# Start-up reordering of layer 0: split constant and weight loads, earlier first hidden stage, and a later schedule for the nodes outside the groups

A Trainium2 kernel in Tile, reviewed for correctness before it was run.

## The reference

~~~python
import numpy as np
import jax
import jax.numpy as jnp
def _softmax(x, axis=-1):
    return jax.nn.softmax(x, axis=axis)
def _gelu(x):
    return jax.nn.gelu(x, approximate=True)
def _silu(x):
    return jax.nn.silu(x)
def _sigmoid(x):
    return jax.nn.sigmoid(x)
def _layernorm(x, axis=-1, eps=1e-5):
    m = jnp.mean(x, axis=axis, keepdims=True)
    v = jnp.var(x, axis=axis, keepdims=True)
    return (x - m) / jnp.sqrt(v + eps)
def _scatter_add(tgt, idx, src, axis=0):
    return tgt.at[idx].add(src)
def _segment_sum(src, seg, n):
    return jax.ops.segment_sum(src, seg, n)
kernel_name = 'mk_adj_resnorm_d4_adj_256_8a2271'
def setup_inputs(seed: int = 0):
    np.random.seed(seed)
    _w = jnp.asarray
    def _rec_inputs():
        import jax
        import jax.numpy as jnp
        _gk = jax.random.key(seed)
        x = -8.015e-05 + 0.9999 * jax.random.normal(jax.random.fold_in(_gk, 1), (128, 64, 256), jnp.float32)
        _a = jax.random.bernoulli(jax.random.fold_in(_gk, 2), 0.0625, (128, 64, 64))
        _a = jnp.logical_or(_a, jnp.swapaxes(_a, -1, -2))
        _a = jnp.logical_or(_a, jnp.eye(64, dtype=bool))
        _af = _a.astype(jnp.float32)
        _af = _af * jax.random.uniform(jax.random.fold_in(_gk, 3), (128, 64, 64), jnp.float32, 0.05, 0.999837)
        adj = _af
        _nm = jnp.ones((128, 64), dtype=bool)
        nodemask = jnp.where(_nm, 1.0, 0.0).astype(jnp.float32)
        return x, adj, nodemask
    x, adj, nodemask = _rec_inputs()
    def _L0_gnn_setup():
        import jax, jax.numpy as jnp
        import numpy as np
        GROUPS = [list(range(25)), [0, 1, 2, 3, 4, 5, 6, 7, 8], [0, 9, 10, 11, 12, 13, 14], [6, 7, 8, 12, 13, 14], [3, 4, 5, 9, 10, 11]]
        B, N, D_IN, D_HID = (8192, 25, 256, 512)
        def _graph_conv(x, adj, W, b):
            n = adj.shape[-1]
            A = adj + jnp.eye(n, dtype=adj.dtype)
            deg = jnp.sum(A, axis=-1)
            deg_safe = jnp.where(deg == 0, 1.0, deg)
            dinv = jnp.where(deg == 0, 0.0, deg_safe ** (-0.5))
            norm_adj = dinv[:, :, None] * A * dinv[:, None, :]
            support = jnp.einsum('bnd,de->bne', x, W)
            out = jnp.einsum('bnm,bme->bne', norm_adj, support) + b
            return jax.nn.relu(out)
        key = jax.random.key(seed)
        ks = jax.random.split(key, 7)
        s1 = float(np.sqrt(6.0 / (D_IN + D_HID)))
        s2 = float(np.sqrt(6.0 / (D_HID + D_IN)))
        return {'x': jax.random.normal(ks[0], (B, N, D_IN), dtype=jnp.float32), 'adj': jax.random.uniform(ks[1], (B, N, N), dtype=jnp.float32), 'W1': jax.random.uniform(ks[2], (5, D_IN, D_HID), jnp.float32, -s1, s1), 'b1': jnp.zeros((5, D_HID), dtype=jnp.float32), 'W2': jax.random.uniform(ks[3], (5, D_HID, D_IN), jnp.float32, -s2, s2), 'b2': jnp.zeros((5, D_IN), dtype=jnp.float32), 'fusion_w': jnp.ones((5,), dtype=jnp.float32)}
    _L0_gnn_all = _L0_gnn_setup()
    _L0_gnn_in = {k: v for k, v in _L0_gnn_all.items() if k in ('W1', 'b1', 'W2', 'b2', 'fusion_w', )}
    del _L0_gnn_all
    def _L1_gnn_setup():
        import jax, jax.numpy as jnp
        import numpy as np
        B, N, F_IN, F_OUT = (8, 2048, 256, 256)
        key = jax.random.key(seed)
        k1, k2, k3, k4 = jax.random.split(key, 4)
        x = jax.random.normal(k1, (B, N, F_IN), dtype=jnp.float32)
        adj = jax.random.uniform(k2, (B, N, N), dtype=jnp.float32)
        W = jax.random.normal(k3, (F_IN, F_OUT), dtype=jnp.float32) * (1.0 / np.sqrt(F_IN))
        b = jax.random.normal(k4, (F_OUT,), dtype=jnp.float32)
        return {'x': x, 'adj': adj, 'W': W, 'b': b}
    _L1_gnn_all = _L1_gnn_setup()
    _L1_gnn_in = {k: v for k, v in _L1_gnn_all.items() if k in ('W', 'b', )}
    del _L1_gnn_all
    def _L2_gnn_setup():
        import jax, jax.numpy as jnp
        import numpy as np
        K = 4
        EPS = 1e-09
        LEAKY_SLOPE = 0.2
        key = jax.random.key(seed)
        k1, k2, k3, k4, k5 = jax.random.split(key, 5)
        B, N, IN, OUT = (8, 2048, 256, 256)
        h = jax.random.normal(k1, (B, N, IN), dtype=jnp.float32)
        adj = jax.random.uniform(k2, (B, N, N), dtype=jnp.float32)
        W = jax.random.normal(k3, (OUT, IN), dtype=jnp.float32) * 0.05
        conv_w = jax.random.normal(k4, (K,), dtype=jnp.float32)
        conv_b = jax.random.normal(k5, (1,), dtype=jnp.float32)
        return {'h': h, 'adj': adj, 'W': W, 'conv_w': conv_w, 'conv_b': conv_b}
    _L2_gnn_all = _L2_gnn_setup()
    _L2_gnn_in = {k: v for k, v in _L2_gnn_all.items() if k in ('W', 'conv_w', 'conv_b', )}
    del _L2_gnn_all
    def _L3_gnn_setup():
        import jax, jax.numpy as jnp
        import numpy as np
        B, N, D, C, L = (64, 512, 256, 256, 5)
        EDGE_P = 0.02
        def _gru_cell(m, h, w_ih, w_hh, b_ih, b_hh):
            gi = m @ w_ih.T + b_ih
            gh = h @ w_hh.T + b_hh
            i_r, i_z, i_n = jnp.split(gi, 3, axis=-1)
            h_r, h_z, h_n = jnp.split(gh, 3, axis=-1)
            r = jax.nn.sigmoid(i_r + h_r)
            z = jax.nn.sigmoid(i_z + h_z)
            n = jnp.tanh(i_n + r * h_n)
            return (1.0 - z) * n + z * h
        key = jax.random.key(seed)
        ks = jax.random.split(key, 8)
        x = jax.random.normal(ks[0], (B, N, D), dtype=jnp.float32)
        adj = (jax.random.uniform(ks[1], (B, N, N)) < EDGE_P).astype(jnp.float32)
        mask = jnp.ones((B, N), dtype=jnp.float32)
        s = 1.0 / np.sqrt(C).astype(np.float32)
        weight = jax.random.uniform(ks[2], (L, C, C), minval=-s, maxval=s, dtype=jnp.float32)
        w_ih = jax.random.uniform(ks[3], (3 * C, C), minval=-s, maxval=s, dtype=jnp.float32)
        w_hh = jax.random.uniform(ks[4], (3 * C, C), minval=-s, maxval=s, dtype=jnp.float32)
        b_ih = jax.random.uniform(ks[5], (3 * C,), minval=-s, maxval=s, dtype=jnp.float32)
        b_hh = jax.random.uniform(ks[6], (3 * C,), minval=-s, maxval=s, dtype=jnp.float32)
        return dict(x=x, adj=adj, mask=mask, weight=weight, w_ih=w_ih, w_hh=w_hh, b_ih=b_ih, b_hh=b_hh)
    _L3_gnn_all = _L3_gnn_setup()
    _L3_gnn_in = {k: v for k, v in _L3_gnn_all.items() if k in ('weight', 'w_ih', 'w_hh', 'b_ih', 'b_hh', )}
    del _L3_gnn_all
    return {
        "x": x,
        "adj": adj,
        "nodemask": nodemask,
        "L0_gnn_W1": _L0_gnn_in["W1"],
        "L0_gnn_b1": _L0_gnn_in["b1"],
        "L0_gnn_W2": _L0_gnn_in["W2"],
        "L0_gnn_b2": _L0_gnn_in["b2"],
        "L0_gnn_fusion_w": _L0_gnn_in["fusion_w"],
        "L1_gnn_W": _L1_gnn_in["W"],
        "L1_gnn_b": _L1_gnn_in["b"],
        "L2_gnn_W": _L2_gnn_in["W"],
        "L2_gnn_conv_w": _L2_gnn_in["conv_w"],
        "L2_gnn_conv_b": _L2_gnn_in["conv_b"],
        "L3_gnn_weight": _L3_gnn_in["weight"],
        "L3_gnn_w_ih": _L3_gnn_in["w_ih"],
        "L3_gnn_w_hh": _L3_gnn_in["w_hh"],
        "L3_gnn_b_ih": _L3_gnn_in["b_ih"],
        "L3_gnn_b_hh": _L3_gnn_in["b_hh"],
    }
def reference(x, adj, nodemask, L0_gnn_W1, L0_gnn_b1, L0_gnn_W2, L0_gnn_b2, L0_gnn_fusion_w, L1_gnn_W, L1_gnn_b, L2_gnn_W, L2_gnn_conv_w, L2_gnn_conv_b, L3_gnn_weight, L3_gnn_w_ih, L3_gnn_w_hh, L3_gnn_b_ih, L3_gnn_b_hh):
    import jax
    import jax.numpy as jnp
    def _L0_gnn_ref(x, adj, W1, b1, W2, b2, fusion_w):
        import jax, jax.numpy as jnp
        import numpy as np
        GROUPS = [list(range(25)), [0, 1, 2, 3, 4, 5, 6, 7, 8], [0, 9, 10, 11, 12, 13, 14], [6, 7, 8, 12, 13, 14], [3, 4, 5, 9, 10, 11]]
        B, N, D_IN, D_HID = (8192, 25, 256, 512)
        def _graph_conv(x, adj, W, b):
            n = adj.shape[-1]
            A = adj + jnp.eye(n, dtype=adj.dtype)
            deg = jnp.sum(A, axis=-1)
            deg_safe = jnp.where(deg == 0, 1.0, deg)
            dinv = jnp.where(deg == 0, 0.0, deg_safe ** (-0.5))
            norm_adj = dinv[:, :, None] * A * dinv[:, None, :]
            support = jnp.einsum('bnd,de->bne', x, W)
            out = jnp.einsum('bnm,bme->bne', norm_adj, support) + b
            return jax.nn.relu(out)
        norm_w = jax.nn.softmax(fusion_w)
        fused = jnp.zeros_like(x)
        for g, idx_list in enumerate(GROUPS):
            idx = jnp.asarray(idx_list)
            x_g = x[:, idx, :]
            adj_g = adj[:, idx][:, :, idx]
            h = _graph_conv(x_g, adj_g, W1[g], b1[g])
            out_g = _graph_conv(h, adj_g, W2[g], b2[g])
            fused = fused.at[:, idx, :].add(norm_w[g] * out_g)
        return fused
    def _L1_gnn_ref(x, adj, W, b):
        import jax, jax.numpy as jnp
        import numpy as np
        B, N, F_IN, F_OUT = (8, 2048, 256, 256)
        n = adj.shape[-1]
        adj = adj + jnp.eye(n, dtype=adj.dtype)[None, :, :]
        deg = adj.sum(axis=-1)
        deg_inv_sqrt = deg ** (-0.5)
        deg_inv_sqrt = jnp.where(jnp.isinf(deg_inv_sqrt), 0.0, deg_inv_sqrt)
        adj_norm = deg_inv_sqrt[:, :, None] * adj * deg_inv_sqrt[:, None, :]
        h = jnp.einsum('bnf,fo->bno', x, W)
        out = jnp.einsum('bnm,bmo->bno', adj_norm, h)
        return out + b
    def _L2_gnn_ref(h, adj, W, conv_w, conv_b):
        import jax, jax.numpy as jnp
        import numpy as np
        K = 4
        EPS = 1e-09
        LEAKY_SLOPE = 0.2
        h_trans = jnp.einsum('bni,oi->bno', h, W)
        row_sum = adj.sum(axis=2, keepdims=True) + EPS
        adj_norm = adj / row_sum
        curr = h_trans
        out = conv_w[0] * curr
        for k in range(1, K):
            curr = jnp.einsum('bnm,bmo->bno', adj_norm, curr)
            out = out + conv_w[k] * curr
        out = out + conv_b[0]
        return jnp.where(out >= 0, out, LEAKY_SLOPE * out)
    def _L3_gnn_ref(x, adj, mask, weight, w_ih, w_hh, b_ih, b_hh):
        import jax, jax.numpy as jnp
        import numpy as np
        B, N, D, C, L = (64, 512, 256, 256, 5)
        EDGE_P = 0.02
        def _gru_cell(m, h, w_ih, w_hh, b_ih, b_hh):
            gi = m @ w_ih.T + b_ih
            gh = h @ w_hh.T + b_hh
            i_r, i_z, i_n = jnp.split(gi, 3, axis=-1)
            h_r, h_z, h_n = jnp.split(gh, 3, axis=-1)
            r = jax.nn.sigmoid(i_r + h_r)
            z = jax.nn.sigmoid(i_z + h_z)
            n = jnp.tanh(i_n + r * h_n)
            return (1.0 - z) * n + z * h
        A = (adj != 0).astype(x.dtype)
        h = x
        for l in range(weight.shape[0]):
            m = jnp.einsum('bnd,de->bne', h, weight[l])
            agg = jnp.einsum('bij,bid->bjd', A, m)
            h = _gru_cell(agg, h, w_ih, w_hh, b_ih, b_hh)
        return h * mask[..., None]
    x = _layernorm(x + _L0_gnn_ref(x, adj, L0_gnn_W1, L0_gnn_b1, L0_gnn_W2, L0_gnn_b2, L0_gnn_fusion_w), axis=-1)
    x = _layernorm(x + _L1_gnn_ref(x, adj, L1_gnn_W, L1_gnn_b), axis=-1)
    x = _layernorm(x + _L2_gnn_ref(x, adj, L2_gnn_W, L2_gnn_conv_w, L2_gnn_conv_b), axis=-1)
    x = _layernorm(x + _L3_gnn_ref(x, adj, nodemask, L3_gnn_weight, L3_gnn_w_ih, L3_gnn_w_hh, L3_gnn_b_ih, L3_gnn_b_hh), axis=-1)
    return x
~~~

## The kernel before

This version passed the check below.

~~~python
from contextlib import ExitStack, nullcontext
import numpy as np
import concourse.bass as bass
import concourse.tile as tile
from concourse import mybir
from concourse._compat import with_exitstack
F32 = mybir.dt.float32
AF = mybir.ActivationFunctionType
ALU = mybir.AluOpType
AX = mybir.AxisListType
PSUM = bass.MemoryType.PSUM
B, N, D, HID, L = 128, 64, 256, 512, 5
NG, NJ = 5, 25
GROUPS = [
    list(range(25)),
    [0, 1, 2, 3, 4, 5, 6, 7, 8],
    [0, 9, 10, 11, 12, 13, 14],
    [6, 7, 8, 12, 13, 14],
    [3, 4, 5, 9, 10, 11],
]
CB = 8
H = CB * N // 2
NCH = B // CB
NP = CB // 2
NE = 15
RUNS = [[(0, 25)], [(0, 9)], [(0, 1), (9, 6)], [(6, 3), (12, 3)], [(3, 3), (9, 3)]]
PER = [5, 14, 16, 21, 21]
TR = max(n * len(g) for n, g in zip(PER, GROUPS))
def kind(g, nb):
    return min(g, 3) + (g > 2 and nb < PER[g])
class Unit:
    def __init__(self, g, first):
        self.g, self.n = g, len(GROUPS[g])
        self.tiles = [(b, min(PER[g], B - b)) for b in range(first, min(B, first + 4 * PER[g]), PER[g])]
        self.rows = [nb * self.n for _, nb in self.tiles]
        self.off = [sum(self.rows[:t]) for t in range(len(self.tiles))]
        self.cols = sum(self.rows)
        self.b0, self.nb = first, sum(nb for _, nb in self.tiles)
        self.same, t = [], 0
        while t < len(self.tiles):
            nb = self.tiles[t][1]
            u = t + sum(m == nb for _, m in self.tiles[t:])
            self.same.append((slice(t, u), nb, nb * self.n, kind(g, nb)))
            t = u
UNITS = [Unit(g, b) for g in (1, 2, 3, 4, 0) for b in range(0, B, 4 * PER[g])]
NU = len(UNITS)
XP = 40
EPS_LN = 1e-5
@with_exitstack
def gnn_stack(
    ctx: ExitStack,
    tc: tile.TileContext,
    x: bass.AP,
    adj: bass.AP,
    maskT: bass.AP,
    w1: bass.AP,
    b1T: bass.AP,
    w2: bass.AP,
    b2: bass.AP,
    fusion_w: bass.AP,
    l1w: bass.AP,
    l1b: bass.AP,
    l2wT: bass.AP,
    conv_w: bass.AP,
    conv_b: bass.AP,
    wlT: bass.AP,
    wihT: bass.AP,
    whhT: bass.AP,
    bihT: bass.AP,
    bhhT: bass.AP,
    c_ident: bass.AP,
    c_pair: bass.AP,
    c_block0: bass.AP,
    c_eye0: bass.AP,
    out: bass.AP,
):
    nc = tc.nc
    wp = ctx.enter_context(tc.tile_pool(name="wp", bufs=1))
    small = ctx.enter_context(tc.tile_pool(name="small", bufs=4))
    keep = ctx.enter_context(tc.tile_pool(name="keep", bufs=1))
    pg = ctx.enter_context(tc.tile_pool(name="pg", bufs=5, space=PSUM))
    pt = ctx.enter_context(tc.tile_pool(name="pt", bufs=3, space=PSUM))
    dram = ctx.enter_context(tc.tile_pool(name="dram", bufs=1, space=bass.MemoryType.DRAM))
    def const(src, shape, name, eng=None, pool=wp):
        t = pool.tile(shape, F32, name=name)
        (eng or nc.sync).dma_start(t, src)
        return t
    def spread(src, n, name, pool=wp, eng=None):
        return const(bass.AP(tensor=src.tensor, offset=src.offset, ap=[[0, 128], [1, n]]), [128, n], name, eng, pool)
    powers, evictions = [], []
    def inv_sqrt(v, n, p, name):
        z = small.tile([p, n], F32, name=name + "z")
        nc.vector.tensor_scalar(z, v, 0.0, None, op0=ALU.is_equal)
        s = small.tile([p, n], F32, name=name + "s")
        nc.vector.tensor_add(s, v, z)
        r = small.tile([p, n], F32, name=name + "r")
        powers.append(nc.gpsimd.tensor_tensor(r, s, mhalf[:p, :n], ALU.pow))
        o = small.tile([p, n], F32, name=name + "o")
        nc.vector.scalar_tensor_tensor(o, v, 0.0, r, op0=ALU.not_equal, op1=ALU.mult)
        return o
    def norm_stats(y, by="v", n=NP, r=128):
        by = (by * n)[:n]
        st = small.tile([128, NP, 6], F32, name="st")
        mv = small.tile([128, NP, 2], F32, name="mv")
        for p in range(n):
            nc.vector.bn_stats(st[:r, p, :], y[:r, p, :])
            nc.vector.bn_aggr(mv[:r, p, :], st[:r, p, :])
        ve = small.tile([128, NP], F32, name="ve")
        nc.vector.tensor_scalar(ve[:r, :n], mv[:r, :n, 1], EPS_LN, None, op0=ALU.add)
        rs = small.tile([128, NP], F32, name="rs")
        nc.gpsimd.tensor_tensor(rs[:r, :n], ve[:r, :n], mhalf[:r, :n], ALU.pow)
        nb = None
        if "a" in by:
            nb = small.tile([128, NP], F32, name="nb")
            nc.vector.scalar_tensor_tensor(nb[:r, :n], mv[:r, :n, 0], -1.0, rs[:r, :n], op0=ALU.mult, op1=ALU.mult)
        return mv, rs, nb
    def norm_apply(y, mv, rs, nb, by="v", n=NP, r=128):
        by = (by * n)[:n]
        for p in range(n):
            v = y[:r, p, :]
            if by[p] == "a":
                nc.scalar.activation(v, v, AF.Identity, bias=nb[:r, p : p + 1], scale=rs[:r, p : p + 1])
            else:
                e = nc.vector if by[p] == "v" else nc.gpsimd
                e.tensor_scalar(v, v, mv[:r, p, 0:1], rs[:r, p : p + 1], op0=ALU.subtract, op1=ALU.mult)
    def layernorm(y, by="v", n=NP, r=128):
        norm_apply(y, *norm_stats(y, by, n, r), by, n, r)
    def interleave(*gens):
        gens = list(gens)
        while gens:
            for g in list(gens):
                try:
                    next(g)
                except StopIteration:
                    gens.remove(g)
    av = adj.rearrange("(c p two) n m -> c (two n) p m", p=NP, two=2)
    ov = out.rearrange("(c p two) n d -> c (two n) p d", p=NP, two=2)
    mhalf = wp.tile([128, NP], F32, name="mhalf")
    nc.vector.memset(mhalf, -0.5)
    xa = [dram.tile([min(XP, B - b), NJ, D], F32, name=f"xa{b}") for b in range(0, B, XP)]
    xb = dram.tile([B, N - NJ, D], F32, name="xb")
    taken = [0]
    def psum(name):
        return pt.tile([128, 512], F32, tag="pt", name=name)
    def psum0(name):
        taken[0] += 1
        if taken[0] % 8 < 5:
            return pg.tile([128, 512], F32, tag="pg", name=name)
        return psum(name)
    def load_adj(c):
        a64 = keep.tile([128, NP, N], F32, name="a64", bufs=2)
        nc.sync.dma_start(a64, av[c])
        adjs[c] = a64
    def load_x(c):
        xt = keep.tile([128, NP, D], F32, name="xt", bufs=5)
        b = c * CB
        for two in range(2):
            for o, m, v in ((0, NJ, xa[b // XP][b % XP : b % XP + CB]), (NJ, N - NJ, xb[b : b + CB])):
                nc.sync.dma_start(
                    xt[two * N + o : two * N + o + m], v.rearrange("(p two) n d -> two n p d", two=2)[two]
                )
        xts[c] = xt
    def gather(src, m, name, pool=keep, tag="ag", bufs=1):
        a = pool.tile([128, 2, NP * 128], F32, tag=tag, name=name, bufs=bufs)
        for k in range(2):
            p = psum("pa")
            for q in range(NP):
                nc.tensor.matmul(
                    p[:, q * 128 : (q + 1) * 128], src[:, q, k * 128 : (k + 1) * 128], m[:, q, :], start=True, stop=True
                )
            nc.scalar.copy(a[:, k, :], p)
        return a
    adjs, xts = {}, {}
    state = {}
    def mid(c):
        a64 = adjs.pop(c)
        Ab = keep.tile([128, NP, 128], F32, name="Ab", bufs=1)
        nc.vector.tensor_mul(
            Ab.rearrange("p q (b m) -> p q b m", b=2),
            a64[:, :, None, :].to_broadcast([128, NP, 2, N]),
            pair[:, None, :, :].to_broadcast([128, NP, 2, N]),
        )
        A01 = keep.tile([128, NP, 128], F32, name="A01", bufs=4)
        nc.vector.tensor_scalar(A01, Ab, 0.0, None, op0=ALU.not_equal)
        rsum = small.tile([128, NP], F32, name="rsum")
        nc.vector.tensor_reduce(rsum, a64, AX.X, ALU.add)
        rdeg = small.tile([128, NP], F32, name="rdeg")
        nc.vector.tensor_scalar(rdeg, rsum, 1.0, None, op0=ALU.add)
        rinv = small.tile([128, NP], F32, name="rinv")
        nc.vector.tensor_scalar(rinv, rsum, 1e-9, None, op0=ALU.add)
        nc.vector.reciprocal(rinv, rinv)
        dinv1 = inv_sqrt(rdeg, NP, 128, "d1")
        nc.vector.tensor_scalar(rsum, rsum, 1e-9, None, op0=ALU.add)
        dg = keep.tile([128, NP, 128], F32, name="dg", bufs=1)
        nc.vector.tensor_mul(
            dg, ident[:, None, :].to_broadcast([128, NP, 128]), rsum[:, :, None].to_broadcast([128, NP, 128])
        )
        poly = keep.tile([128, NP, 128], F32, tag="poly", name="poly3", bufs=2)
        nc.scalar.activation(poly, dg, AF.Identity, scale=cw[:, 2:3])
        An = keep.tile([128, NP, 128], F32, name="An", bufs=1)
        nc.vector.tensor_mul(An, Ab, rinv[:, :, None].to_broadcast([128, NP, 128]))
        yield
        AT1 = keep.tile([128, NP, 128], F32, name="AT1", bufs=1)
        p = psum("pT1").rearrange("p (q n) -> p q n", q=NP)
        for q in range(NP):
            nc.tensor.transpose(p[:, q, :], Ab[:, q, :], ident)
        nc.vector.scalar_tensor_tensor(poly, p, cw[:, 3:4], poly, op0=ALU.mult, op1=ALU.add)
        nc.vector.tensor_add(AT1, p, ident[:, None, :].to_broadcast([128, NP, 128]))
        nc.vector.tensor_mul(AT1, AT1, dinv1[:, :, None].to_broadcast([128, NP, 128]))
        yield
        xt = xts.pop(c)
        p = psum("pp").rearrange("p (q n) -> p q n", q=NP)
        for q in range(NP):
            nc.tensor.matmul(p[:, q, :], An[:, q, :], poly[:, q, :], start=True, stop=True)
        poly = keep.tile([128, NP, 128], F32, tag="poly", name="poly1", bufs=2)
        nc.vector.scalar_tensor_tensor(poly, dg, cw[:, 1:2], p, op0=ALU.mult, op1=ALU.add)
        ag = gather(xt, AT1, "ag1")
        nc.vector.tensor_add(xt, xt, l1bs[:, None, :].to_broadcast([128, NP, D]))
        p = psum("pp").rearrange("p (q n) -> p q n", q=NP)
        for q in range(NP):
            nc.tensor.matmul(p[:, q, :], An[:, q, :], poly[:, q, :], start=True, stop=True)
        poly = keep.tile([128, NP, 128], F32, tag="poly", name="poly0", bufs=2)
        nc.vector.scalar_tensor_tensor(poly, dg, cw[:, 0:1], p, op0=ALU.mult, op1=ALU.add)
        yield
        for u in range(NP // 2):
            p = psum("pd").rearrange("p (q d) -> p q d", q=2)
            for h in range(2):
                q = 2 * u + h
                for k in range(2):
                    nc.tensor.matmul(
                        p[:, h, :], ag[:, k, q * 128 : (q + 1) * 128], L1W[:, k, :], start=k == 0, stop=k == 1
                    )
            for h in range(2):
                q = 2 * u + h
                nc.vector.scalar_tensor_tensor(
                    xt[:, q, :], p[:, h, :], dinv1[:, q : q + 1], xt[:, q, :], op0=ALU.mult, op1=ALU.add
                )
        norm = norm_stats(xt)
        yield
        norm_apply(xt, *norm)
        yield
        ag = gather(xt, poly, "ag2")
        yield
        for u in range(NP // 2):
            p = psum("pd").rearrange("p (q d) -> p q d", q=2)
            for h in range(2):
                q = 2 * u + h
                for k in range(2):
                    nc.tensor.matmul(
                        p[:, h, :], ag[:, k, q * 128 : (q + 1) * 128], L2W[:, k, :], start=k == 0, stop=k == 1
                    )
            v = keep.tile([128, 2, D], F32, name="v", bufs=1)
            for h in range(2):
                q = 2 * u + h
                nc.scalar.activation(v[:, h, :], p[:, h, :], AF.Identity, bias=cb, scale=rinv[:, q : q + 1])
            nc.vector.scalar_tensor_tensor(v, v, 0.2, v, op0=ALU.mult, op1=ALU.max)
            nc.vector.tensor_add(xt[:, 2 * u : 2 * u + 2, :], v, xt[:, 2 * u : 2 * u + 2, :])
        norm = norm_stats(xt)
        yield
        norm_apply(xt, *norm)
        state[c] = (xt, A01)
        yield
    def both(*gens):
        for g in gens:
            yield from g
    def const_later(src, shape, name):
        return const(src, shape, name, nc.gpsimd)
    ctx.enter_context(tc.manual_schedule(engines={mybir.EngineType.PE}))
    with ExitStack() as c0:
        w0 = c0.enter_context(tc.tile_pool(name="w0", bufs=1))
        work = c0.enter_context(tc.tile_pool(name="work0", bufs=1))
        W1 = w0.tile([128, NG, 2, HID], F32, name="W1")
        W2 = w0.tile([128, NG, 4, D], F32, name="W2")
        F = w0.tile([128, 2, B, NE], F32, name="F")
        loads, A, AG, HG, S2, Z, XO = {}, {}, {}, {}, {}, {}, {}
        def load0(i, after=None):
            u = UNITS[i]
            qa = [nc.scalar, nc.sync] if i == 0 else [nc.sync]
            qx = nc.gpsimd if i < 3 else nc.sync
            a = work.tile([TR, 4, NJ], F32, name="a", bufs=3)
            xg = work.tile([TR, 4, D], F32, name="xg", bufs=6)
            for t, (b0, nb) in enumerate(u.tiles):
                b = slice(b0, b0 + nb)
                row = 0
                for f, m in RUNS[u.g]:
                    rows = slice(row, row + nb * m)
                    row += nb * m
                    w = u.n if u.g < 2 else NE
                    qa[t % len(qa)].dma_start(a[rows, t, :w], adj[b, f : f + m, 0:w])
                    with tc.issue_after(after.ins) if after else nullcontext():
                        qx.dma_start(xg[rows, t, :], x[b, f : f + m, :])
            loads[i] = a, xg
        def prep(i):
            u = UNITS[i]
            a, xg = loads.pop(i)
            ae = work.tile([TR, 4, NJ], F32, name="ae", bufs=2)
            A0 = work.tile([TR, 4, TR], F32, name="A0", bufs=1)
            AT = work.tile([TR, 4, TR], F32, name="AT", bufs=4)
            p = psum0("pT").rearrange("p (t n) -> p t n", t=4)
            scale = []
            for ts, nb, r, k in u.same:
                w, c = ts.stop - ts.start, 0
                for f, m in [(0, u.n)] if u.g < 2 else RUNS[u.g]:
                    nc.vector.tensor_add(
                        ae[:r, ts, c : c + m], a[:r, ts, f : f + m], eye0[:r, k, None, c : c + m].to_broadcast([r, w, m])
                    )
                    c += m
                av = ae[:r, ts, : u.n]
                deg = small.tile([TR, w], F32, name="deg")
                nc.vector.tensor_reduce(deg[:r], av, AX.X, ALU.add)
                dinv = inv_sqrt(deg[:r], w, r, "d0")
                nc.vector.tensor_mul(av, av, dinv[:, :, None].to_broadcast([r, w, u.n]))
                o, c = 0, 0
                for _, m in RUNS[u.g]:
                    nc.vector.tensor_mul(
                        A0[:r, ts, o : o + nb * m].rearrange("p t (b n) -> p t b n", n=m),
                        ae[:r, ts, None, c : c + m].to_broadcast([r, w, nb, m]),
                        block0[:r, None, k, o : o + nb * m].rearrange("p t (b n) -> p t b n", n=m)
                        .to_broadcast([r, w, nb, m]),
                    )
                    o, c = o + nb * m, c + m
                for t in range(ts.start, ts.stop):
                    nc.tensor.transpose(p[:r, t, :r], A0[:r, t, :r], ident[:r, :r])
                scale.append((AT[:r, ts, :r], p[:r, ts, :r], dinv[:, :, None].to_broadcast([r, w, r])))
            for v in scale:
                evictions.append(nc.vector.tensor_mul(*v))
            A[i] = AT, xg
        def aggregate(i):
            u = UNITS[i]
            AT, xg = A[i]
            ag0 = work.tile([128, 2, 512], F32, name="ag0", bufs=2)
            for k in range(2):
                p = psum0("pa0")
                for t, r in enumerate(u.rows):
                    nc.tensor.matmul(
                        p[:, u.off[t] : u.off[t] + r], xg[:r, t, k * 128 : (k + 1) * 128], AT[:r, t, :r],
                        start=True, stop=True,
                    )
                nc.scalar.copy(ag0[:, k, : u.cols], p[:, : u.cols])
            AG[i] = ag0
        def hidden(i):
            u = UNITS[i]
            ag0 = AG.pop(i)
            hg = keep.tile([128, 4, 512], F32, tag="NI", name="hg", bufs=2)
            for e in range(4):
                p = psum0("ph")[:, : u.cols]
                for k in range(2):
                    nc.tensor.matmul(
                        p, W1[:, u.g, k, e * 128 : (e + 1) * 128], ag0[:, k, : u.cols], start=k == 0, stop=k == 1
                    )
                nc.scalar.activation(hg[:, e, : u.cols], p, AF.Relu, bias=b1[:, u.g * 4 + e : u.g * 4 + e + 1])
            HG[i] = hg
        def support(i):
            u = UNITS[i]
            hg, s2 = HG.pop(i), []
            for v in range(0, len(u.tiles), 2):
                p = psum0("ps").rearrange("p (t d) -> p t d", t=2)
                ts = range(v, min(v + 2, len(u.tiles)))
                for t in ts:
                    for e in range(4):
                        nc.tensor.matmul(
                            p[: u.rows[t], t - v, :], hg[:, e, u.off[t] : u.off[t] + u.rows[t]], W2[:, u.g, e, :],
                            start=e == 0, stop=e == 3,
                        )
                sv = work.tile([TR, 2, D], F32, name="s2", bufs=4)
                if u.rows[ts[0]] == u.rows[ts[-1]]:
                    nc.scalar.copy(sv[: u.rows[v], : len(ts), :], p[: u.rows[v], : len(ts), :])
                else:
                    for t in ts:
                        nc.scalar.copy(sv[: u.rows[t], t - v, :], p[: u.rows[t], t - v, :])
                s2 += [sv[:, t - v, :] for t in ts]
            S2[i] = s2
        def add(i):
            u = UNITS[i]
            AT, xg = A.pop(i)
            s2 = S2.pop(i)
            z = work.tile([128, 2, 512], F32, name="z", bufs=2)
            for k in range(2):
                p = psum0("po")
                for t, r in enumerate(u.rows):
                    nc.tensor.matmul(
                        p[:, u.off[t] : u.off[t] + r], s2[t][:r, k * 128 : (k + 1) * 128], AT[:r, t, :r],
                        start=True, stop=True,
                    )
                nc.scalar.activation(
                    z[:, k, : u.cols], p[:, : u.cols], AF.Relu, bias=gb2[:, u.g, k : k + 1], scale=gw[:, u.g : u.g + 1]
                )
            if u.g < 2:
                zv = z[:, :, : u.cols].rearrange("p k (b n) -> p k b n", n=u.n)[:, :, :, : min(NE, u.n)]
                Fv = F[:, :, u.b0 : u.b0 + u.nb, : min(NE, u.n)]
                o = zv if u.g == 0 else Fv
                nc.vector.tensor_add(o, Fv, zv)
                Z[i] = z, xg
                return
            for ts, nb, r, _ in u.same:
                w, o = ts.stop - ts.start, 0
                b0 = u.tiles[ts.start][0]
                for f, m in RUNS[u.g]:
                    for k in range(2):
                        Fv = F[:, k, b0 : b0 + w * nb, f : f + m].rearrange("p (t b) n -> p t b n", t=w)
                        zv = z[:, k, u.off[ts.start] : u.off[ts.start] + w * r].rearrange("p (t c) -> p t c", t=w)
                        zv = zv[:, :, o : o + nb * m].rearrange("p t (b n) -> p t b n", n=m)
                        nc.vector.tensor_add(Fv, Fv, zv)
                    o += nb * m
        def finish(i):
            u = UNITS[i]
            z, xg = Z.pop(i)
            for v in range(0, len(u.tiles), 2):
                p = psum0("pse").rearrange("p (t d) -> p t d", t=2)
                ts = range(v, min(v + 2, len(u.tiles)))
                for t in ts:
                    r = u.rows[t]
                    for k in range(2):
                        nc.tensor.transpose(
                            p[:r, t - v, k * 128 : (k + 1) * 128], z[:, k, u.off[t] : u.off[t] + r], ident
                        )
                r = u.rows[v]
                if u.rows[ts[-1]] == r:
                    nc.vector.tensor_add(xg[:r, v : v + len(ts), :], p[:r, : len(ts), :], xg[:r, v : v + len(ts), :])
                else:
                    for t in ts:
                        r = u.rows[t]
                        nc.vector.tensor_add(xg[:r, t, :], p[:r, t - v, :], xg[:r, t, :])
            for ts, _, r, _ in u.same:
                layernorm(xg[:, ts], n=ts.stop - ts.start, r=r)
            for t, (b, nb) in enumerate(u.tiles):
                nc.sync.dma_start(xa[b // XP][b % XP : b % XP + nb], xg[: u.rows[t], t, :])
        def load_others(i):
            m = min(NP, N - NJ - NP * i)
            t = keep.tile([128, NP, D], F32, tag="xt", name="xo", bufs=5)
            nc.sync.dma_start(t[:, :m], x[:, NJ + NP * i : NJ + NP * i + m, :])
            XO[i] = t[:, :m]
        def others(i):
            layernorm(XO[i], n=XO[i].shape[1])
        def store_others(i):
            t = XO.pop(i)
            nc.sync.dma_start(xb[:, NP * i : NP * i + t.shape[1], :], t)
        eye0 = const(c_eye0, [TR, 5, NJ], "eye0", nc.scalar, w0)
        load0(0)
        ident = const(c_ident, [128, 128], "ident", nc.scalar)
        block0 = const(c_block0, [TR, 5, TR], "block0", nc.scalar, w0)
        nc.vector.memset(F, 0.0)
        b1 = const(b1T, [128, NG * 4], "b1", nc.scalar, w0)
        b2c = const(b2.rearrange("g (k p) -> p (g k)", p=128), [128, NG * 2], "b2", nc.scalar, w0)
        fw = spread(fusion_w, NG, "fw", w0, nc.scalar)
        def load_weights(g):
            nc.sync.dma_start(W1[:, g], w1[g].rearrange("(k p) e -> p k e", p=128))
            nc.sync.dma_start(W2[:, g], w2[g].rearrange("(k p) e -> p k e", p=128))
        load_weights(1)
        def products(l, q):
            p = psum0("pf").rearrange("p (j e) -> p j e", j=2)
            for j in range(2):
                for k in range(2):
                    nc.tensor.matmul(
                        p[:, j, :], wls[l][:, k, j * 128 : (j + 1) * 128], ih[:, q, k, :], start=k == 0, stop=k == 1
                    )
            return p
        early = both(mid(0), mid(1))
        places = [(1, 1), (1, 2), (2, 1), (2, 2), (2, 2), (3, 1), (3, 2), (3, 2)]
        places += [(4, 0), (4, 0), (4, 1), (4, 2), (4, 2), (5, 1), (5, 2), (5, 2)]
        def early_stage(i, place):
            for _ in range(places.count((i - g0, place))):
                next(early)
        def stage(f, i, first=0):
            if first <= i < NU:
                f(i)
        g0 = next(i for i, u in enumerate(UNITS) if u.g == 0)
        for i in range(-2, NU + 1):
            if i >= 0:
                stage(load0, i + 3)
            stage(add, i - 1)
            stage(aggregate, i + 1)
            early_stage(i, 0)
            stage(support, i)
            if i == NU:
                folds = [products(0, q) for q in range(3)]
            stage(finish, i - 1, g0)
            early_stage(i, 1)
            if i == -1:
                with tc.issue_after(evictions[0].ins):
                    prep(1)
            else:
                stage(prep, i + 2)
            if i < 0:
                load0(i + 3, powers[-1])
                load_weights(i + 4)
            stage(hidden, i + 1)
            early_stage(i, 2)
            if i == 0:
                for g in (4, 0):
                    load_weights(g)
            for f, o in ((store_others, i - 1), (others, i), (load_others, i + 2)):
                if 0 <= o < 10:
                    f(o)
            if i == -1:
                with tc.issue_after(evictions[0].ins):
                    fm = small.tile([128, 1], F32, name="fm")
                    nc.vector.tensor_reduce(fm, fw, AX.X, ALU.max, negate=True)
                    fe = small.tile([128, NG], F32, name="fe")
                    nc.scalar.activation(fe, fw, AF.Exp, bias=fm)
                    fs = small.tile([128, 1], F32, name="fs")
                    nc.vector.reduce_sum(fs, fe, axis=AX.X)
                    fr = small.tile([128, 1], F32, name="fr")
                    nc.vector.reciprocal(fr, fs)
                    gw = w0.tile([128, NG], F32, name="gw")
                    nc.vector.tensor_scalar(gw, fe, fr, None, op0=ALU.mult)
                    gb2 = w0.tile([128, NG, 2], F32, name="gb2")
                    nc.vector.tensor_mul(gb2, b2c.rearrange("p (g k) -> p g k", k=2), gw[:, :, None].to_broadcast([128, NG, 2]))
            elif i == 1:
                with tc.issue_after(powers[-1].ins):
                    pair = const_later(c_pair, [128, 2, N], "pair")
                    cw = spread(conv_w, 4, "cw", eng=nc.gpsimd)
                    cb = spread(conv_b, 1, "cb", eng=nc.gpsimd)
                    l1bs = spread(l1b, D, "l1bs", eng=nc.gpsimd)
                    L1W = const_later(l1w.rearrange("(k p) e -> p k e", p=128), [128, 2, D], "L1W")
                    L2W = const_later(l2wT.rearrange("(k p) e -> p k e", p=128), [128, 2, D], "L2W")
                    bih = const_later(bihT, [128, 6], "bih")
                    bhh = const_later(bhhT, [128, 6], "bhh")
                    mask = const_later(maskT, [128, B // 2], "mask")
                brz = wp.tile([128, 4], F32, name="brz")
                nc.vector.tensor_add(brz, bih[:, 0:4], bhh[:, 0:4])
            elif i == 4:
                ih = keep.tile([128, 4, 2, D], F32, tag="RZ", name="ih", bufs=2)
                wl = keep.tile([128, 4, 2, D], F32, tag="RZ", name="wl", bufs=2)
                wls = [wl[:, l] for l in range(4)] + [ih[:, 3]]
                with tc.issue_after(powers[-1].ins):
                    for q in range(3):
                        nc.gpsimd.dma_start(ih[:, q], wihT[:, q * D : (q + 1) * D].rearrange("(k p) e -> p k e", p=128))
                    for l in range(L):
                        nc.gpsimd.dma_start(wls[l], wlT[l].rearrange("(k p) e -> p k e", p=128))
            elif i == g0:
                for c in (0, 1):
                    load_adj(c)
            elif i == g0 + 1:
                for c in (0, 1):
                    load_x(c)
        for _ in early:
            pass
    work = ctx.enter_context(tc.tile_pool(name="work", bufs=1, reuse_waits="tile"))
    WHH = work.tile([128, 3, 7, 128], F32, name="WHH")
    V = [work.tile([128, 3, 7, 128], F32, name=f"V{l}") for l in range(L)]
    def factors(w, w21):
        nc.vector.tensor_add(w[:, 4, :], w21, w[:, 3, :])
        nc.gpsimd.tensor_sub(w[:, 6, :], w[:, 0, :], w21)
        nc.vector.tensor_sub(w[:, 5, :], w[:, 4, :], w[:, 0, :])
        nc.vector.tensor_sub(w[:, 2, :], w[:, 1, :], w[:, 5, :])
    def fold():
        w21 = work.tile([128, 3, 128], F32, name="wh21")
        wv = whhT.rearrange("(k p) (q e) -> k p q e", p=128, q=3)
        nc.gpsimd.dma_start(w21, wv[0, :, :, 128:])
        for k in range(2):
            nc.gpsimd.dma_start(WHH[:, :, k, :], wv[k, :, :, :128])
        nc.gpsimd.dma_start(WHH[:, :, 3, :], wv[1, :, :, 128:])
        for l in range(L):
            for q in range(3):
                p = products(l, q) if l else folds[q]
                w = V[l][:, q]
                nc.scalar.copy(w[:, 0:2, :], p[:, :, 0:128])
                nc.scalar.copy(w[:, 3, :], p[:, 1, 128:256])
                v21 = work.tile([128, 128], F32, name="w21", bufs=2)
                nc.scalar.copy(v21, p[:, 0, 128:256])
                factors(w, v21)
                if l == 0:
                    factors(WHH[:, q], w21[:, q, :])
                yield
    def sums(a, name):
        t = work.tile([128, 4, H], F32, tag="T" + name, name="T" + name, bufs=2)
        nc.gpsimd.tensor_sub(t[:, 0:2, :], a[:, :, H:], a[:, 0, :].rearrange("p (s n) -> p s n", s=2))
        nc.gpsimd.tensor_sub(t[:, 2, :], a[:, 1, H:], t[:, 0, :])
        nc.gpsimd.tensor_sub(t[:, 3, :], a[:, 1, :H], t[:, 2, :])
        return t
    class Gates:
        def __init__(self, C, sides, name):
            self.C, self.sides, self.name = C, sides, name
            self.copies = {}
        def multiply(self, bank, i):
            for g, side in enumerate(self.sides):
                for m, (w, q, a, t) in enumerate(side):
                    rhs = {
                        1: a[:, 0, :H], 2: a[:, 1, :H], 3: a[:, 1, H:], 4: t[:, 3, :], 5: t[:, 0, :], 6: t[:, 2, :],
                        7: t[:, 1, :],
                    }[i]
                    nc.tensor.matmul(
                        bank[:, g, :], w[:, q, i - 1, :], rhs, start=i in (1, 2, 5) and g == 0 and m == 0,
                        stop=m == len(side) - 1, skip_group_check=True,
                    )
        def bank(self, s):
            return pg.tile([128, 2, H], F32, tag="pg", name=f"p{s}{self.name}")
        def product(self, i):
            C = self.C
            if i == 1:
                self.a = self.bank("a")
            if i in (1, 6, 7, 4):
                self.multiply(self.a, i)
                if i != 4:
                    c = self.copies[i] = work.tile([128, 2, H], F32, tag="copy", name=f"c{i}", bufs=4)
                    with tc.high_priority():
                        nc.scalar.copy(c, self.a)
                if i == 7:
                    nc.vector.tensor_add(C[:, :, 1, H:], self.d, self.copies.pop(7))
            elif i == 2:
                b = self.bank("b")
                self.multiply(b, i)
                nc.vector.tensor_add(C[:, :, 0, :H], b, self.copies.pop(1))
            else:
                if i == 5:
                    self.d = self.bank("d")
                self.multiply(self.d, i)
                if i == 3:
                    nc.vector.tensor_add(C[:, :, 0, H:], self.d, self.copies.pop(6))
    class Chunk:
        def __init__(self, c):
            self.c, self.l = c, 0
            self.xt, self.A01 = state.pop(c)
        def transpose(self, src, k, name):
            p = psum(name)
            for q in range(NP):
                nc.tensor.transpose(p[:, q * 128 : (q + 1) * 128], src(q, k), ident)
            return p
        def state_of_layer2(self, k):
            if k:
                self.hT = work.tile([128, 2, NP * 128], F32, tag="hT", name="hT", bufs=4)
            p = self.transpose(lambda q, k: self.xt[:, q, k * 128 : (k + 1) * 128], k, "pT3")
            nc.scalar.copy(self.hT[:, k, :], p)
            if not k:
                self.th = sums(self.hT, "h")
        def messages(self, h=None):
            self.agg = gather(self.xt if h is None else h, self.A01, "agg", work, "agg", 2)
            self.ta = sums(self.agg, "a")
        def rz(self, i):
            if i == 1:
                self.RZ = keep.tile([128, 2, 2, NP * 128], F32, tag="RZ", name="RZ", bufs=2)
                self.g = Gates(
                    self.RZ, [[(WHH, q, self.hT, self.th), (V[self.l], q, self.agg, self.ta)] for q in (0, 1)], "rz"
                )
            self.g.product(i)
            RZ = self.RZ
            for q in range(2):
                b = brz[:, 2 * q : 2 * q + 1], brz[:, 2 * q + 1 : 2 * q + 2]
                if i == 7:
                    nc.scalar.activation(RZ[:, q, 1, H:], RZ[:, q, 1, H:], AF.Sigmoid, bias=b[1])
                elif i == 4:
                    nc.scalar.activation(RZ[:, q, 1, :H], self.g.a[:, q, :], AF.Sigmoid, bias=b[1])
                elif i == 3:
                    nc.scalar.activation(RZ[:, q, 0, :], RZ[:, q, 0, :], AF.Sigmoid, bias=b[0])
        def n(self, i):
            if i == 1:
                self.NI = keep.tile([128, 2, 2, NP * 128], F32, tag="NI", name="NI", bufs=2)
                self.gn = Gates(
                    self.NI, [[(V[self.l], 2, self.agg, self.ta)], [(WHH, 2, self.hT, self.th)]], "n"
                )
            self.gn.product(i)
            I, n, r = self.NI[:, 0], self.NI[:, 1], self.RZ[:, 0]
            if i == 7:
                self.reset(1, slice(H, 2 * H), I[:, 1, H:], n[:, 1, H:])
            elif i == 4:
                self.reset(1, slice(0, H), self.gn.a[:, 0, :], self.gn.a[:, 1, :])
                self.hn = work.tile([128, 2, NP * 128], F32, tag="hT", name="hn", bufs=4)
                self.update(1)
            elif i == 3:
                self.reset(0, slice(0, 2 * H), I[:, 0, :], n[:, 0, :])
                self.update(0)
        def reset(self, j, f, i, h):
            n, r = self.NI[:, 1], self.RZ[:, 0]
            nc.vector.scalar_tensor_tensor(n[:, j, f], h, bhh[:, 4 + j : 5 + j], r[:, j, f], op0=ALU.add, op1=ALU.mult)
            nc.vector.tensor_add(n[:, j, f], i, n[:, j, f])
        def update(self, j):
            n, d, z = self.NI[:, 1, j, :], self.RZ[:, 0, j, :], self.RZ[:, 1, j, :]
            nc.scalar.activation(n, n, AF.Tanh, bias=bih[:, 4 + j : 5 + j])
            nc.vector.tensor_sub(d, self.hT[:, j, :], n)
            nc.vector.tensor_mul(d, d, z)
            nc.vector.tensor_add(self.hn[:, j, :], d, n)
        def turn(self, k):
            last = self.l == L - 1
            if k:
                self.hT = self.hn
                if not last:
                    self.h = work.tile([128, NP, D], F32, name="h", bufs=1)
            p = self.transpose(lambda q, k: self.hT[:, k, q * 128 : (q + 1) * 128], k, "pT4")
            pv = p.rearrange("p (q f) -> p q f", q=NP)
            f = slice(k * 128, (k + 1) * 128)
            if not last:
                with tc.high_priority():
                    nc.scalar.copy(self.h[:, :, f], pv)
                if not k:
                    self.th = sums(self.hT, "h")
            else:
                for q in range(NP):
                    nc.vector.scalar_tensor_tensor(
                        self.xt[:, q, f], pv[:, q, :], mask[:, self.c * NP + q : self.c * NP + q + 1], self.xt[:, q, f],
                        op0=ALU.mult, op1=ALU.add,
                    )
        def close(self):
            if self.l < L - 1:
                self.messages(self.h)
            else:
                layernorm(self.xt, "av" if self.c == NCH - 1 else "g" if self.c == NCH - 2 else "a")
                for h in range(2):
                    nc.sync.dma_start(ov[self.c][:, 2 * h : 2 * h + 2], self.xt[:, 2 * h : 2 * h + 2])
            self.l += 1
    rows = []
    weights = fold()
    for c in (0, 1):
        for _ in range(6):
            next(weights)
        rows.append(Chunk(c))
        rows[c].state_of_layer2(1)
        rows[c].state_of_layer2(0)
        rows[c].messages()
    for _ in weights:
        pass
    before = None
    filler = iter(())
    for s in range(NCH * L):
        u, t = s // (2 * L) * 2, s % (2 * L)
        if t == 0:
            for _ in filler:
                pass
            if u + 2 < NCH:
                for c in (u + 2, u + 3):
                    load_adj(c)
                    load_x(c)
                filler = both(mid(u + 2), mid(u + 3))
        x, w = rows[s % 2], before
        nxt = None
        x.rz(1)
        if w:
            w.n(4)
        x.rz(2)
        if w:
            w.n(3)
        x.rz(6)
        next(filler, None)
        x.rz(5)
        x.rz(7)
        x.n(1)
        if w:
            w.turn(1)
            if w.l == L - 1 and w.c + 2 < NCH:
                nxt = Chunk(w.c + 2)
                nxt.state_of_layer2(1)
        x.rz(4)
        if w:
            w.turn(0)
            if nxt:
                nxt.state_of_layer2(0)
        x.n(6)
        x.rz(3)
        if w:
            w.close()
            if nxt:
                nxt.messages()
                rows[(s + 1) % 2] = nxt
        if s < NCH * L - 1:
            x.n(2)
        x.n(5)
        next(filler, None)
        x.n(7)
        before = x
    before.n(4)
    before.n(2)
    before.n(3)
    before.turn(1)
    before.turn(0)
    before.close()
def _constants():
    ident = np.eye(128, dtype=np.float32)
    b128 = np.arange(128) // N
    pair = np.repeat((b128[:, None] == np.arange(2)[None]).astype(np.float32), N, axis=1).reshape(128, 2, N)
    block = np.zeros((TR, 5, TR), np.float32)
    eye = np.zeros((TR, 5, NJ), np.float32)
    for g, nb in [(0, PER[0]), (1, PER[1]), (2, PER[2]), (3, PER[3]), (3, B % PER[3])]:
        graph = np.concatenate([np.repeat(np.arange(nb), n) for _, n in RUNS[g]])
        local = np.concatenate(
            [sum(m for _, m in RUNS[g][:i]) + np.tile(np.arange(n), nb) for i, (_, n) in enumerate(RUNS[g])]
        )
        r, k = len(graph), kind(g, nb)
        block[:r, k, :r] = graph[:, None] == graph[None]
        eye[np.arange(r), k, local] = 1.0
    return {"ident": ident, "pair": pair, "block0": block, "eye0": eye}
def kernel(**inputs):
    import concourse.bacc as _bacc
    from concourse.bass_utils import run_bass_kernel_spmd as _run
    def columns(v, n):
        return np.asarray(v).reshape(n, 128).T
    given = {
        "x": inputs["x"],
        "adj": inputs["adj"],
        "maskT": columns(inputs["nodemask"], B // 2),
        "w1": inputs["L0_gnn_W1"],
        "b1T": columns(inputs["L0_gnn_b1"], NG * 4),
        "w2": inputs["L0_gnn_W2"],
        "b2": inputs["L0_gnn_b2"],
        "fusion_w": inputs["L0_gnn_fusion_w"],
        "l1w": inputs["L1_gnn_W"],
        "l1b": inputs["L1_gnn_b"],
        "l2wT": np.asarray(inputs["L2_gnn_W"]).T,
        "conv_w": inputs["L2_gnn_conv_w"],
        "conv_b": inputs["L2_gnn_conv_b"],
        "wlT": np.asarray(inputs["L3_gnn_weight"]).transpose(0, 2, 1),
        "wihT": np.asarray(inputs["L3_gnn_w_ih"]).T,
        "whhT": np.asarray(inputs["L3_gnn_w_hh"]).T,
        "bihT": columns(inputs["L3_gnn_b_ih"], 6),
        "bhhT": columns(inputs["L3_gnn_b_hh"], 6),
    }
    given.update({f"c_{k}": v for k, v in _constants().items()})
    nc = _bacc.Bacc("TRN2", target_bir_lowering=False, num_devices=1)
    arrays, args = {}, {}
    for name, v in given.items():
        a = np.ascontiguousarray(v)
        arrays[f"in_{name}_dram"] = a
        args[name] = nc.dram_tensor(f"in_{name}_dram", a.shape, mybir.dt.from_np(a.dtype), kind="ExternalInput").ap()
    args["out"] = nc.dram_tensor("out_0_dram", (B, N, D), F32, kind="ExternalOutput").ap()
    with tile.TileContext(nc) as tc:
        gnn_stack(tc, **args)
    r = _run(nc, [arrays], core_ids=[0])
    return r.results[0]["out_0_dram"]
~~~

## The change

The change shortens the start of the layer-0 pipeline. It loads `block0` in slices so the first unit's slice arrives first, splits each group's weights into `load_first` (W1) and `load_second` (W2) so each arrives just before use, and issues the loads of unit 2 earlier. On the PE, `hidden(0)` now runs ahead of `prep(1)`, and `aggregate(1)` runs behind `support(0)`. The load, normalise and store steps for the 39 ungrouped nodes each move one trip later, which keeps their traffic out of the start.

~~~diff
--- before.py
+++ after.py
@@ -437,17 +437,20 @@
             nc.sync.dma_start(xb[:, NP * i : NP * i + t.shape[1], :], t)
         eye0 = const(c_eye0, [TR, 5, NJ], "eye0", nc.scalar, w0)
         load0(0)
         ident = const(c_ident, [128, 128], "ident", nc.scalar)
-        block0 = const(c_block0, [TR, 5, TR], "block0", nc.scalar, w0)
+        block0 = w0.tile([TR, 5, TR], F32, name="block0")
+        for ks in (slice(1, 2), slice(2, 5), slice(0, 1)):
+            nc.scalar.dma_start(block0[:, ks], c_block0[:, ks])
         nc.vector.memset(F, 0.0)
         b1 = const(b1T, [128, NG * 4], "b1", nc.scalar, w0)
         b2c = const(b2.rearrange("g (k p) -> p (g k)", p=128), [128, NG * 2], "b2", nc.scalar, w0)
         fw = spread(fusion_w, NG, "fw", w0, nc.scalar)
-        def load_weights(g):
+        def load_first(g):
             nc.sync.dma_start(W1[:, g], w1[g].rearrange("(k p) e -> p k e", p=128))
+        def load_second(g):
             nc.sync.dma_start(W2[:, g], w2[g].rearrange("(k p) e -> p k e", p=128))
-        load_weights(1)
+        load_first(1)
         def products(l, q):
             p = psum0("pf").rearrange("p (j e) -> p j e", j=2)
             for j in range(2):
                 for k in range(2):
@@ -468,29 +471,40 @@
         for i in range(-2, NU + 1):
             if i >= 0:
                 stage(load0, i + 3)
             stage(add, i - 1)
-            stage(aggregate, i + 1)
+            if i:
+                stage(aggregate, i + 1)
             early_stage(i, 0)
             stage(support, i)
+            if not i:
+                aggregate(1)
             if i == NU:
                 folds = [products(0, q) for q in range(3)]
             stage(finish, i - 1, g0)
             early_stage(i, 1)
             if i == -1:
+                hidden(0)
                 with tc.issue_after(evictions[0].ins):
                     prep(1)
             else:
                 stage(prep, i + 2)
-            if i < 0:
-                load0(i + 3, powers[-1])
-                load_weights(i + 4)
-            stage(hidden, i + 1)
+                stage(hidden, i + 1)
+            if i == -2:
+                load0(1, powers[0])
+                load_second(1)
+                load0(2, powers[0])
+                load_first(2)
+            elif i == -1:
+                load_second(2)
+                load_first(3)
+            elif i == 0:
+                load_second(3)
+                for g in (4, 0):
+                    load_first(g)
+                    load_second(g)
             early_stage(i, 2)
-            if i == 0:
-                for g in (4, 0):
-                    load_weights(g)
-            for f, o in ((store_others, i - 1), (others, i), (load_others, i + 2)):
+            for f, o in ((store_others, i - 2), (others, i - 1), (load_others, i + 1)):
                 if 0 <= o < 10:
                     f(o)
             if i == -1:
                 with tc.issue_after(evictions[0].ins):
~~~

## The check

The check is the build for the chip, then a run in the instruction-level simulator with its race detector on. The run must end, and the outputs must be finite and agree with the reference within bounds. The ways it can end:

A. it passes
B. a data race: two accesses to the same memory (SBUF, PSUM or DRAM) that nothing orders, a PSUM bank conflict among them
C. a semaphore race: a wait that different increments can meet, or an increment or clear that is not ordered with a wait and can change what the wait sees
D. deadlock or hang: instructions wait on each other for ever, whether the build finds the cycle, the simulator stops, or the run times out
E. NaN or inf turns up in an output or on the way
F. wrong values: finite, but they differ from the reference by more than the check allows
G. a read of memory that was never written or still holds another tile's data, or an access out of bounds
H. the build refuses the kernel: no space, an operand or instruction that the hardware rules do not allow, or a check of the builder such as low-precision accumulation
I. the chip stops the program with an error

## The review, before the run

**Schedule numbers.** The units per group are 3 (g=1), 2 (g=2), 2 (g=3), 2 (g=4) and 7 (g=0). That gives `NU` = 16 and `g0` = 9, and the loop runs i = -2..16.

**Least trusted place: DRAM tile `xb`.** It is written only by `store_others(o)`, which fills `xb[:, 4o : 4o+m]`. There are ten such stores, and o = 9 covers columns 36..38. It is read by `load_x(c)`, which takes `xb[b : b + CB]` with all 39 columns.

Nothing orders these two except the order in which the code states them, because Tile derives its dependencies from that order.

- Before the change, `(store_others, i - 1)` put o = 9 at i = 10. The `for f, o` loop stands ahead of `elif i == g0 + 1`, so the last store came just before `load_x(0)` and `load_x(1)`, also at i = 10. There was no slack.
- After the change, `(store_others, i - 2)` puts o = 8 at i = 10 and o = 9 at i = 11. The `elif i == g0 + 1` branch was not moved. Both `load_x` calls are therefore traced while columns 36..38 of `xb` have no writer.

Tile sees a read followed by a write and makes the last store wait for the load. This is not a race; the stale order is enforced.

The bytes were never written, so the simulator supplies NaN for nodes 61..63 of batches 0..15. These land on partitions 61..63 and 125..127 of `xt`. `gather(xt, AT1, "ag1")` contracts over partitions, so NaN reaches every node of each graph in chunks 0 and 1. Chunks 2 and up are loaded after the loop and are complete.

**`xa`.** `finish(9)` runs at i = 10, ahead of `load_x`, and stores batches 0..19. Chunks 0 and 1 need 0..15, so this is safe.

**Weights.**
- `W1[:,1]` is loaded before the loop, and `W2[:,1]` at i = -2 before `support(0)`.
- Group 2 comes at i = -2 and -1, and group 3 at i = -1 and 0.
- Groups 4 and 0 come at i = 0.
- The first use of group 2 is `hidden(3)` at i = 2. All are safe.

**`block0`.** Slices 1:2, 2:5 and 0:1 cover all five kinds. The shapes match, and unit 0 uses kind 1.

**Issue-order edges.** `powers[0]` exists after `prep(0)`, since unit 0 has one entry in `same`. `evictions[0]` is also set there. Both edges point backwards, so there is no cycle.

**PE order.**
- After `prep(0)`, `aggregate(0)`, `hidden(0)` and `prep(1)` come first, then `support(0)`, `aggregate(1)`, `prep(2)` and `hidden(1)`.
- `aggregate(1)` is called once only, because `if i:` skips the other call at i = 0.
- `hidden(0)` needs `ag0` and `b1`, both traced earlier.
- `gw` and `gb2` are ready before `add(0)` at i = 1.

**Slots.**
- Tag `a` has three buffers for units 0..2, and unit 3 waits only for `prep(0)`.
- `xg` has six buffers, `AT` four and `hg` two. For `AT`, `hg` and the `xg` of groups 1 to 4 each release comes from earlier PE work; the `xg` of group 0 is released by its store in `finish`.
- `A0` has one buffer, and its transposes run in unit order.
- Tag `xt` has five buffers. At i = 10 the live tiles are at most xo8, xo9, xt0 and xt1, so there is no slot deadlock.

**PSUM.** `psum0` only permutes its calls. Every bank is evicted by ScalarE or VectorE work that does not wait on later PE instructions. No start or stop flags changed.

**Numerics.** No arithmetic changed.

The remaining doubt is how the tool names it. A DMA reads never-written DRAM, and that shows itself as NaN in `xt` and everything after it.

Chances: A 3%, B 2%, C 0.5%, D 2%, E 52%, F 3%, G 36%, H 1%, I 0.5%.

Forecast: E.

## The result

The version produced NaN or inf.

~~~text
NonfiniteError: xb_78 has 3072 nan elements, 7.6923076923076925%
~~~

## The repair

A later version passed the same check. Against the failing version:

~~~diff
--- before.py
+++ after.py
@@ -503,9 +503,10 @@
                     load_first(g)
                     load_second(g)
             early_stage(i, 2)
-            for f, o in ((store_others, i - 2), (others, i - 1), (load_others, i + 1)):
-                if 0 <= o < 10:
-                    f(o)
+            for f, j in ((store_others, i - 1), (others, i), (load_others, i + 2)):
+                for o in range(10):
+                    if min(o + 1, 9) == j:
+                        f(o)
             if i == -1:
                 with tc.issue_after(evictions[0].ins):
                     fm = small.tile([128, 1], F32, name="fm")
~~~

## Why

**The fault.** The DRAM tile `xb`, `[B, N - NJ, D]` = `[128, 39, 256]`, is filled by ten calls of `store_others`. Each call writes `xb[:, NP * i : NP * i + t.shape[1], :]`, which is four columns for o = 0..8. The call with o = 9 writes only the last three, columns 36..38.

Its reader is `load_x(c)`, which takes `xb[b : b + CB]` with all 39 columns. `load_x(0)` and `load_x(1)` are called under `elif i == g0 + 1`. The groups 1, 2, 3 and 4 make 3, 2, 2 and 2 units, so `g0` is 9 and the loads stand in trip i = 10.

**Order before the change.** `(store_others, i - 1)` called o = 9 in trip 10. In the loop body, `for f, o` stands ahead of the `elif` chain. The last store was therefore stated just before the first load, with nothing to spare.

**Order in the failing version.** `(store_others, i - 2)` calls o = 8 in trip 10 and o = 9 in trip 11. The branch with `load_x` did not move. When the loads of chunks 0 and 1 are traced, columns 36..38 have no writer yet.

Tile takes dependencies from the order of the code. It can make the later store wait for these loads, but it cannot make the loads wait for a store that comes after them. The read of unwritten bytes is therefore a fixed order, not a race.

**The message.** One DMA of `load_x` on `xb` takes one `two` half of eight batches: 4 batches × 39 columns × 256 = 39936 elements. The missing part is 4 × 3 × 256 = 3072 elements. That is 3/39 = 7.6923 %, exactly the count and the share printed, and the name `xb_78` fits the tile. The simulator fills unwritten memory with NaN, and its finite check met that at this read.

**The repair.** The new loop calls `f(o)` when `min(o + 1, 9) == j`, with j = i - 1 for `store_others`, i for `others` and i + 2 for `load_others`.
- For o = 0..8, loading falls in trip o - 1, normalising in o + 1 and storing in o + 2. These are the same trips as in the failing version.
- For o = 9, the three steps move to trips 7, 9 and 10 instead of 8, 10 and 11.

Both o = 8 and o = 9 are now stored in trip 10, ahead of `load_x`, so every column of `xb` has a writer before the first read. The part that cures is the store of o = 9 in trip 10. Moving its load and its `layernorm` forward keeps the three steps in sequence.

This is a true cure, since the bytes read are now the computed ones. It keeps the intended delay for the other nine blocks.

The repair touches no other line. The slices of `block0`, `load_first` and `load_second`, the moved `hidden(0)` and `aggregate(1)`, and the earlier `load0(2, powers[0])` all stand unchanged in the version that passed. None of them caused this failure.

**Not settled.** The message does not say which of the four `xb` loads (two chunks, two halves) was reported. How far the NaN would have spread past `xt` was not run.

## On a chip

Yes: the code order itself puts the load of columns 36..38 before their store, so a chip would load whatever those DRAM bytes held for nodes 61..63 of batches 0..15 and carry it through the adjacency products into other nodes of those graphs. If the stale bytes were finite, the result could be wrong values rather than NaN. This rests on the code; nothing shown runs it on a chip or says what unwritten DRAM holds there.

## The review in hindsight

The review was right in cause and letter. The deciding step was to put trip numbers on both ends of `xb`: "o = 8 at i = 10 and o = 9 at i = 11", set against "The `elif i == g0 + 1` branch was not moved." It also noted that the old schedule had no slack, and that Tile enforces the stated order, which closed B.

The missing columns 36..38 that it derived are exactly the 3 of 39 that the tool counted.

One detail differs. The review expected the fault to show "as NaN in `xt` and everything after it", while the tool reported it on the source, `xb`, at the read. The 36 % left on G was doubt about naming only; the place and mechanism were the same.

## What to carry to other kernels

When a stage of a hand-staged loop is moved by a trip, find every consumer of what it writes, including those fired by a fixed trip number such as `elif i == g0 + 1`, and compare the last producing trip with the first consuming one. A DRAM scratch tile filled in pieces must have its last piece stored, in code order, before the first load that spans it. Tile's dependencies follow code order, so a load stated too early is faithfully kept too early. A NaN share in a tool message can be matched to the missing piece: here 3 of 39 columns.
